# A change to a kernel

A Trainium2 kernel in raw Bass. Each change is traced through the code before it is run; then its result is given, and at the end why.

## The inputs

From the reference program:

~~~python
kernel_name = 'mk_conv_preact_d2_conv_nchw256_b1e158'
_drawn_inputs = setup_inputs
def setup_inputs(seed: int = 0):
    np.random.seed(seed)
    _w = jnp.asarray
    def _rec_inputs():
        import jax
        import jax.numpy as jnp
        _gk = jax.random.key(seed)
        x = -0.000125 + 0.9999 * jax.random.normal(jax.random.fold_in(_gk, 1), (8, 256, 128, 128), jnp.float32)
        return x
    x = _rec_inputs()
    def _L0_conv_setup():
        import jax, jax.numpy as jnp
        import numpy as np
        HEADS = 4
        DIM_HEAD = 32
        EPS = 1e-05
        key = jax.random.key(seed)
        ks = jax.random.split(key, 4)
        B, dim, H, W = (8, 256, 128, 128)
        hidden = HEADS * DIM_HEAD
        x = jax.random.normal(ks[0], (B, dim, H, W), dtype=jnp.float32)
        qkv_w = jax.random.normal(ks[1], (3 * hidden, dim), dtype=jnp.float32) * (1.0 / np.sqrt(dim))
        conv_w = jax.random.normal(ks[2], (dim, hidden), dtype=jnp.float32) * (1.0 / np.sqrt(hidden))
        conv_b = jax.random.normal(ks[3], (dim,), dtype=jnp.float32) * 0.01
        gamma = jnp.ones((dim,), dtype=jnp.float32)
        beta = jnp.zeros((dim,), dtype=jnp.float32)
        return {'x': x, 'qkv_w': qkv_w, 'conv_w': conv_w, 'conv_b': conv_b, 'gamma': gamma, 'beta': beta}
    _L0_conv_all = _L0_conv_setup()
    _L0_conv_in = {k: v for k, v in _L0_conv_all.items() if k in ('qkv_w', 'conv_w', 'conv_b', 'gamma', 'beta', )}
    del _L0_conv_all
    def _L1_conv_setup():
        import jax, jax.numpy as jnp
        import numpy as np
        key = jax.random.key(seed)
        k1, k2, k3, k4 = jax.random.split(key, 4)
        B, C, O, H, W = (32, 256, 256, 56, 56)
        HID = max(C // 16, 8)
        x = jax.random.normal(k1, (B, C, H, W), dtype=jnp.float32)
        w_conv = jax.random.normal(k2, (O, C, 1, 1), dtype=jnp.float32) / np.sqrt(C)
        w_se1 = jax.random.normal(k3, (HID, C), dtype=jnp.float32) / np.sqrt(C)
        w_se_out = jax.random.normal(k4, (O * C, HID), dtype=jnp.float32) / np.sqrt(HID)
        return {'x': x, 'w_conv': w_conv, 'w_se1': w_se1, 'w_se_out': w_se_out}
    _L1_conv_all = _L1_conv_setup()
    _L1_conv_in = {k: v for k, v in _L1_conv_all.items() if k in ('w_conv', 'w_se1', 'w_se_out', )}
    del _L1_conv_all
    return {
        "x": x,
        "L0_conv_qkv_w": _L0_conv_in["qkv_w"],
        "L0_conv_conv_w": _L0_conv_in["conv_w"],
        "L0_conv_conv_b": _L0_conv_in["conv_b"],
        "L0_conv_gamma": _L0_conv_in["gamma"],
        "L0_conv_beta": _L0_conv_in["beta"],
        "L1_conv_w_conv": _L1_conv_in["w_conv"],
        "L1_conv_w_se1": _L1_conv_in["w_se1"],
        "L1_conv_w_se_out": _L1_conv_in["w_se_out"],
    }
def setup_inputs(seed=0):
    import zlib
    import numpy as np
    out = dict(_drawn_inputs(seed))
    spreads = {'L0_conv_gamma': (1.0, 0.6), 'L0_conv_beta': (0.0, 0.1)}
    factors = {'L0_conv_qkv_w': 8.0, 'L0_conv_conv_w': 8.0, 'L0_conv_conv_b': 8.0}
    for name, (base, spread) in spreads.items():
        noise = np.random.default_rng([zlib.crc32(name.encode()), seed]).standard_normal(out[name].shape)
        drawn = base * np.exp(spread * noise) if base else spread * noise
        out[name] = jnp.asarray(drawn.astype(out[name].dtype))
    for name, factor in factors.items():
        out[name] = (out[name] * factor).astype(out[name].dtype)
    return out
~~~

## The kernel

This version passes the check below.

~~~python
import concourse.bass as bass
from concourse import mybir
from contextlib import ExitStack
F32 = mybir.dt.float32
F32R = mybir.dt.float32r
ALU = mybir.AluOpType
ACT = mybir.ActivationFunctionType
AXX = mybir.AxisListType.X
P = 128
HEADS, DH = 4, 32
HID = HEADS * DH
GC = 8
T = 512
NT = T // P
EPS = 1e-5
BIG = 3.0e38
def block_program(nc, x, qkv_w, conv_w, conv_b, gamma, beta, w_conv, w_se1, w_se_out, out):
    B, C, H, W = x.shape
    N = H * W
    NH = C // P
    NCH = N // T
    NPR = NCH // 2
    NQ = NPR // 4
    J = w_se1.shape[0]
    G1 = HID + 1
    x_v = x.rearrange("b (h p) r w -> b p h (r w)", p=P)
    out_v = out.rearrange("b (h p) r w -> b p h (r w)", p=P)
    q_dram = nc.dram_tensor("q_dram", (B, P, N), F32, kind="Internal").ap()
    se_dram = nc.dram_tensor("se_dram", (NH, P, C * J), F32, kind="Internal").ap()
    ctx = ExitStack()
    with ctx:
        def sb(name, shape, dtype=F32):
            return ctx.enter_context(nc.sbuf_tensor(name, shape, dtype))
        def sem(name):
            return ctx.enter_context(nc.semaphore(name))
        x_sb = sb("x_sb", [P, NH, N])
        ident = sb("ident", [P, P])
        ones = sb("ones", [P, P])
        group = sb("group", [P, P])
        headmask = sb("headmask", [P, P])
        powers = sb("powers", [P, NH])
        wqvk = sb("wqvk", [P, 2, NH, 3 * HID], F32R)
        convT = sb("convT", [P, C])
        w1T = sb("w1T", [P, NH, C])
        se1T = sb("se1T", [P, NH, J])
        vecs = sb("vecs", [P, 3, NH])
        work = sb("work", [P, 8 * T])
        e_k = work[:, 0:2 * T].rearrange("p (u n) -> p u n", u=2)
        q_sb = work[:, 2 * T:4 * T].rearrange("p (u a d) -> p u a d", u=2, d=DH)
        qT = work[:, 4 * T:6 * T].rearrange("p (u n) -> p u n", u=2)
        e_kT = work[:, 6 * T:7 * T].rearrange("p (t c) -> p t c", t=NT)
        xn = sb("xn", [P, NH, T])
        xhl = sb("xhl", [P, 2, 2, NH, T], F32R)
        v_sb = sb("v_sb", [P, 2, NT, G1])
        qn = sb("qn", [P, 2, NT, G1])
        qm = sb("qm", [P, NT * HEADS])
        qsum = sb("qsum", [P, NT * HEADS])
        qinv = sb("qinv", [P, 2, NT * HEADS])
        negk = sb("negk", [P, 1])
        negmax = sb("negmax", [P, 2])
        alpha = sb("alpha", [P, 2])
        acc = sb("acc", [P, G1])
        gram = sb("gram", [P, G1])
        bn = sb("bn", [P, NH, NCH, 6])
        mv = sb("mv", [P, NH, 2])
        sm = sb("sm", [P, 24, NH])
        MT = sb("MT", [P, C])
        ctxm = sb("ctxm", [P, P])
        gs = sb("gs", [P, G1])
        pz = sb("pz", [P, C])
        hid = sb("hid", [P, 4, J])
        sq = sb("sq", [P, NH, NCH])
        WB = sb("WB", [P, NH, C])
        WS = sb("WS", [P, 2, NH, C], F32R)
        ql = sb("ql", [P, 2, 2 * T])
        (DEV, SVAR, RR, NB, DELTA, D2, VB, RS, A, TT, CC, SQS, AD, MEAN1, VAR1, DEV1, S1, R1, POOL,
         VEC, DD) = (sm[:, n, :] for n in range(21))
        se_sb = [xhl[:, :, :, :, :].rearrange("p u s h n -> p (u s h n)").bitcast(F32), work[:, :]]
        pooled = pz[:, :].rearrange("p (h c) -> p h c", h=NH)
        wq_raw = work[:, 0:3 * C].rearrange("p (t c) -> p t c", t=3)
        cw_raw = work[:, 3 * C:4 * C].rearrange("p (t c) -> p t c", t=NH)
        w1_raw = work[:, 4 * C:6 * C].rearrange("p (t c) -> p t c", t=NH)
        PS = ctx.enter_context(nc.psum_tensor("PS", [P, 8, T], F32))
        ps_k = PS[:, 0, :]
        ps_qv = [PS[:, 1 + 2 * u:3 + 2 * u, :].rearrange("p a (b c) -> p (a b) c", c=2 * HID)
                 for u in range(2)]
        ps_eT, ps_qT, ps_cg = PS[:, 5, :], PS[:, 6, :], PS[:, 7, :]
        ring = [PS[:, 1 + n, :] for n in range(4)]
        w_in = [sem(f"w_in{n}") for n in range(4)]
        se_out = [sem(f"se_out{n}") for n in range(NH)]
        se_in = [sem(f"se_in{n}") for n in range(NH)]
        pool_step, consts = sem("pool_step"), sem("consts")
        w_tr, w_cp = sem("w_tr"), sem("w_cp")
        x_in = [sem(f"x_in{n}") for n in range(4)]
        out_st = [sem(f"out_st{n}") for n in range(4)]
        q_st = [sem(f"q_st{n}") for n in range(2)]
        q_in = [sem(f"q_in{n}") for n in range(2)]
        sp_passed = sem("sp_passed")
        xh_ready, xl_ready = sem("xh_ready"), sem("xl_ready")
        xn_ready, k_ready, qv_ready = sem("xn_ready"), sem("k_ready"), sem("qv_ready")
        negmax_ready, ek_ready, alpha_ready = sem("negmax_ready"), sem("ek_ready"), sem("alpha_ready")
        q_shift, q_exp, q_inv, qn_ready = sem("q_shift"), sem("q_exp"), sem("q_inv"), sem("qn_ready")
        v_ready, eT_ps, eT_sb = sem("v_ready"), sem("eT_ps"), sem("eT_sb")
        qT_ps, qT_sb, cg_ready, cg_used = sem("qT_ps"), sem("qT_sb"), sem("cg_ready"), sem("cg_used")
        x1h_ready, x1l_ready = sem("x1h_ready"), sem("x1l_ready")
        ring_full, ring_used, sq_done = sem("ring_full"), sem("ring_used"), sem("sq_done")
        s0 = [sem(f"s0_{n}") for n in range(6)]
        s1 = [sem(f"s1_{n}") for n in range(8)]
        s2 = [sem(f"s2_{n}") for n in range(12)]
        block = ctx.enter_context(nc.Block())
        PARTS = ((0, 0), (0, 1), (1, 0))
        RING = 2 * 2 * NCH
        @block.sync
        def _(sp):
            sp.dma_start(wq_raw, qkv_w.rearrange("(t p) c -> p t c", p=P)).then_inc(w_in[0], 16)
            sp.dma_start(cw_raw, conv_w.rearrange("(t p) c -> p t c", p=P)).then_inc(w_in[1], 16)
            sp.dma_start(w1_raw, w_conv.rearrange("(t p) c i j -> p t (c i j)", p=P)).then_inc(w_in[2], 16)
            def load_pair(b, i, u):
                sp.dma_start(x_sb[:, :, bass.ds(i * (8 * T) + u * (2 * T), 2 * T)],
                             x_v[b, :, :, bass.ds(i * (8 * T) + u * (2 * T), 2 * T)]).then_inc(x_in[u], 16)
            with sp.Fori(0, NQ) as i:
                for u in range(4):
                    sp.wait_ge(x_in[u], i * 16)
                    load_pair(0, i, u)
            with nc.allow_non_contiguous_dma("vectors and the squeeze weights, once"):
                for n, v in enumerate((conv_b, gamma, beta)):
                    sp.dma_start(vecs[:, n, :], v.rearrange("(h p) -> p h", p=P)).then_inc(w_in[3], 16)
                    sp.wait_ge(w_in[3], 16 * (n + 1))
                for h in range(NH):
                    sp.dma_start(se1T[:, h, :], w_se1[:, h * P:(h + 1) * P].rearrange("j p -> p j")).then_inc(w_in[3], 16)
                    sp.wait_ge(w_in[3], 16 * (h + 4))
                for h in range(NH):
                    sp.dma_start(se_dram[h].rearrange("p (o j) -> p o j", j=J),
                                 w_se_out.rearrange("(o h p) j -> h p o j", h=NH, p=P)[h]).then_inc(se_out[h], 16)
            def store_pair(b, i, u):
                sp.wait_ge(ring_used, b * RING + i * 16 + (2 * NCH + 4 * (u + 1)) + 3)
                sp.sem_inc(sp_passed, 1)
                sp.wait_ge(out_st[u], b * (NQ * 16) + i * 16)
                sp.sem_inc(sp_passed, 1)
                sp.dma_start(out_v[b, :, :, bass.ds(i * (8 * T) + u * (2 * T), 2 * T)],
                             x_sb[:, :, bass.ds(i * (8 * T) + u * (2 * T), 2 * T)]).then_inc(out_st[u], 16)
            def load_next(b, i, u):
                sp.wait_ge(out_st[u], b * (NQ * 16) + (i + 1) * 16)
                sp.sem_inc(sp_passed, 1)
                sp.wait_ge(x_in[u], b * (NQ * 16) + (i + NQ) * 16)
                sp.sem_inc(sp_passed, 1)
                load_pair(b + 1, i, u)
            def image(b, last):
                with sp.Fori(0, NPR) as i:
                    for u in range(2):
                        sp.wait_ge(qT_sb, b * NCH + i * 2 + u + 1)
                        sp.dma_start(q_dram[b, :, bass.ds(i * (2 * T) + u * T, T)], qT[:, u, :]).then_inc(q_st[u], 16)
                def load_queries(i, u):
                    sp.wait_ge(ring_full, b * RING + i * 8 + u * 4)
                    sp.sem_inc(sp_passed, 1)
                    sp.dma_start(ql[:, u, :], q_dram[b, :, bass.ds(i * (4 * T) + u * (2 * T), 2 * T)])\
                      .then_inc(q_in[u], 16)
                for u in range(2):
                    sp.wait_ge(q_st[u], (b + 1) * (NPR * 16))
                sp.sem_inc(sp_passed, 1)
                for u in range(2):
                    load_queries(0, u)
                sp.wait_ge(s1[0], b + 1)
                sp.sem_inc(sp_passed, 1)
                for h in range(NH):
                    sp.wait_ge(se_out[h], 16)
                    sp.dma_start(se_sb[h], se_dram[h]).then_inc(se_in[h], 16)
                with sp.Fori(1, NPR // 2) as i:
                    for u in range(2):
                        load_queries(i, u)
                if last:
                    with sp.Fori(0, NQ) as i:
                        for u in range(4):
                            store_pair(b, i, u)
                    return
                for u in range(4):
                    store_pair(b, 0, u)
                    if u >= 2:
                        load_next(b, 0, u - 2)
                with sp.Fori(0, NQ - 1) as i:
                    for u in range(4):
                        store_pair(b, i + 1, u)
                        load_next(b, i + (u // 2), (u + 2) % 4)
                for u in range(2, 4):
                    load_next(b, NQ - 1, u)
            with sp.Fori(0, B - 1) as b:
                image(b, False)
            image(B - 1, True)
            for u in range(4):
                sp.wait_ge(out_st[u], B * NQ * 16)
        @block.gpsimd
        def _(pool):
            steps = [0]
            def step(ins):
                steps[0] += 1
                ins.then_inc(pool_step, 1)
                pool.wait_ge(pool_step, steps[0])
            step(nc.gpsimd.memset(ident[:, :], 0.0))
            step(nc.gpsimd.affine_select(out=ident[:, :], in_=ident[:, :], compare_op=ALU.not_equal, fill=1.0,
                                         base=0, pattern=[[-1, P]], channel_multiplier=1))
            step(nc.gpsimd.memset(ones[:, :], 1.0))
            step(nc.gpsimd.memset(powers[:, :], -0.5))
            step(nc.gpsimd.memset(v_sb[:, :, :, HID:G1], 1.0))
            step(nc.gpsimd.memset(qn[:, :, :, HID:G1], 1.0))
            for tile, size, value in ((group, GC, 1.0 / GC), (headmask, DH, float(DH) ** -0.5 / N)):
                step(nc.gpsimd.memset(tile[:, :], value))
                v = tile[:, :].rearrange("p (g s) -> p g s", s=size)
                step(nc.gpsimd.affine_select(out=v, in_=v, compare_op=ALU.is_ge, fill=0.0, base=0,
                                             pattern=[[-size, P // size], [0, size]], channel_multiplier=1))
                step(nc.gpsimd.affine_select(out=v, in_=v, compare_op=ALU.is_ge, fill=0.0, base=size - 1,
                                             pattern=[[size, P // size], [0, size]], channel_multiplier=-1))
            pool.sem_inc(consts, 1)
            with pool.Fori(0, B) as b:
                pool.wait_ge(s0[4], b + 1)
                nc.gpsimd.tensor_tensor(RR, S1, powers[:, :], ALU.pow).then_inc(s0[5], 1)
                c0 = b * NCH
                def low(g, u):
                    pool.wait_ge(xh_ready, g + 1)
                    nc.gpsimd.tensor_tensor(xhl[:, u, 1, :, :], xn[:, :, :], xhl[:, u, 0, :, :].bitcast(F32),
                                            ALU.subtract).then_inc(xl_ready, 1)
                def queries(g, u):
                    pool.wait_ge(q_inv, g + 1)
                    pool.wait_ge(cg_ready, g)
                    nc.gpsimd.tensor_tensor(
                        qn[:, u, :, 0:HID].rearrange("p t (e d) -> p t e d", d=DH),
                        q_sb[:, u, :, :].rearrange("p (t e) d -> p t e d", e=HEADS),
                        qinv[:, u, :].rearrange("p (t e) -> p t e", e=HEADS)[:, :, :, None]
                        .to_broadcast([P, NT, HEADS, DH]), ALU.mult).then_inc(qn_ready, 1)
                low(c0, 0)
                with pool.Fori(0, NPR - 1) as i:
                    low(c0 + i * 2 + 1, 1)
                    queries(c0 + i * 2, 0)
                    low(c0 + i * 2 + 2, 0)
                    queries(c0 + i * 2 + 1, 1)
                low(c0 + (NCH - 1), 1)
                queries(c0 + (NCH - 2), 0)
                queries(c0 + (NCH - 1), 1)
                pool.wait_ge(s1[6], b + 1)
                nc.gpsimd.tensor_tensor(RS, VB, powers[:, :], ALU.pow).then_inc(s1[7], 1)
                pool.wait_ge(s2[4], b + 1)
                nc.gpsimd.tensor_tensor(R1, S1, powers[:, :], ALU.pow).then_inc(s2[5], 1)
                with pool.Fori(0, NPR) as i:
                    for u in range(2):
                        pool.wait_ge(x1h_ready, c0 + i * 2 + u + 1)
                        nc.gpsimd.tensor_tensor(xhl[:, u, 1, :, :], x_sb[:, :, bass.ds(i * (2 * T) + u * T, T)],
                                                xhl[:, u, 0, :, :].bitcast(F32), ALU.subtract).then_inc(x1l_ready, 1)
        @block.scalar
        def _(act):
            def high(g, u):
                act.wait_ge(xn_ready, g + 1)
                act.wait_ge(qv_ready, g)
                nc.scalar.activation(xhl[:, u, 0, :, :], xn[:, :, :], ACT.Copy).then_inc(xh_ready, 1)
            def exp_k(b, g, u):
                act.wait_ge(negmax_ready, g + 1)
                act.wait_ge(eT_ps, g)
                nc.scalar.activation(e_k[:, u, :], ps_k, ACT.Exp, bias=negmax[:, u:u + 1]).then_inc(ek_ready, 1)
                act.wait_ge(cg_used, g)
                nc.scalar.activation(alpha[:, u:u + 1], negmax[:, 1 - u:2 - u], ACT.Exp, scale=-1.0,
                                     bias=negmax[:, u:u + 1]).then_inc(alpha_ready, 1)
            def copy_v(g, u):
                act.wait_ge(q_shift, g + 2)
                act.wait_ge(cg_ready, g)
                nc.scalar.activation(v_sb[:, u, :, 0:HID], ps_qv[u][:, :, HID:2 * HID], ACT.Copy).then_inc(v_ready, 1)
            def exp_q(g, u):
                act.wait_ge(q_shift, g + 2)
                nc.scalar.activation(q_sb[:, u, :, :], q_sb[:, u, :, :], ACT.Exp).then_inc(q_exp, 1)
            def copy_eT(g, u):
                act.wait_ge(eT_ps, g + 2)
                act.wait_ge(cg_ready, g + 1)
                nc.scalar.activation(e_kT[:, :, :], ps_eT.rearrange("p (t c) -> p t c", t=NT), ACT.Copy)\
                  .then_inc(eT_sb, 1)
            def copy_qT(g, u, spilled):
                act.wait_ge(qT_ps, g + 1)
                act.wait_ge(q_st[u], spilled)
                nc.scalar.activation(qT[:, u, :], ps_qT, ACT.Copy).then_inc(qT_sb, 1)
            def image(b):
                c0 = b * NCH
                high(c0, 0)
                high(c0 + 1, 1)
                exp_k(b, c0, 0)
                copy_v(c0, 0)
                exp_q(c0, 0)
                def step(g, u, spilled, more=True):
                    if more:
                        high(g + 1, 1 - u)
                    exp_k(b, g, u)
                    copy_eT(g - 1, 1 - u)
                    copy_v(g, u)
                    copy_qT(g - 1, 1 - u, spilled)
                    exp_q(g, u)
                st0 = b * (NPR * 16)
                with act.Fori(0, NPR - 1) as i:
                    step(c0 + i * 2 + 1, 1, st0 + i * 16)
                    step(c0 + i * 2 + 2, 0, st0 + i * 16)
                step(c0 + (NCH - 1), 1, st0 + (NPR - 1) * 16, False)
                copy_eT(c0 + (NCH - 1), 1)
                copy_qT(c0 + (NCH - 1), 1, st0 + (NPR - 1) * 16)
                act.wait_ge(s1[6], b + 1)
                with act.Fori(0, NPR) as i:
                    for u in range(2):
                        for h in range(NH):
                            n = i * 4 + 2 * u + h
                            act.wait_ge(ring_used, b * RING + n + 4)
                            act.wait_ge(sq_done, b * (2 * NCH) + n)
                            nc.scalar.activation(ps_k, x_sb[:, h, bass.ds(i * (2 * T) + u * T, T)],
                                                 ACT.Square, bias=NB[:, h:h + 1],
                                                 accum_out=sq[:, h, bass.ds(i * 2 + u, 1)]).then_inc(sq_done, 1)
                act.wait_ge(s2[7], b + 1)
                nc.scalar.activation(hid[:, 0, :], ps_qT[:, 8:8 + J], ACT.Exp, scale=-1.0).then_inc(s2[8], 1)
                with act.Fori(0, NPR) as i:
                    for u in range(2):
                        if u == 0:
                            act.wait_ge(s2[9], b + 1)
                        act.wait_ge(ring_full, b * RING + (2 * NCH) + i * 4 + 2 * u + 2)
                        nc.scalar.activation(xhl[:, u, 0, :, :], x_sb[:, :, bass.ds(i * (2 * T) + u * T, T)],
                                             ACT.Copy).then_inc(x1h_ready, 1)
            with act.Fori(0, B) as b:
                image(b)
        @block.tensor
        def _(pe):
            mm = nc.tensor.matmul
            pe.wait_ge(consts, 1)
            for n in range(3):
                pe.wait_ge(w_in[n], 16)
            tr = 0
            for raw_w, blocks in ((wq_raw, 3), (cw_raw, 1), (w1_raw, 2)):
                for h in range(NH):
                    if raw_w is cw_raw:
                        srcs = [cw_raw[:, h, :]]
                    else:
                        srcs = [raw_w[:, t, h * P:(h + 1) * P] for t in range(blocks)]
                    if tr >= 2:
                        pe.wait_ge(w_cp, tr - 1)
                    for t, s in enumerate(srcs):
                        last = nc.tensor.transpose(PS[:, tr % 2, t * P:(t + 1) * P], s, ident[:, :])
                    last.then_inc(w_tr, 1)
                    tr += 1
            pe.wait_ge(w_cp, 6)
            pe.sem_inc(cg_ready, 1)
            pe.sem_inc(eT_ps, 1)
            pe.sem_inc(ring_full, 4)
            def products(g, u):
                pe.wait_ge(xl_ready, g + 1)
                pe.wait_ge(ek_ready, g)
                n = 0
                for h in range(NH):
                    for a, b in PARTS:
                        last = mm(ps_k, wqvk[:, a, h, 2 * HID:3 * HID], xhl[:, u, b, h, :],
                                  start=(n == 0), stop=(n == len(PARTS) * NH - 1))
                        n += 1
                last.then_inc(k_ready, 1)
                pe.wait_ge(v_ready, g)
                for t in range(NT):
                    n = 0
                    for h in range(NH):
                        for a, b in PARTS:
                            last = mm(ps_qv[u][:, t, :], xhl[:, u, a, h, t * P:(t + 1) * P], wqvk[:, b, h, 0:2 * HID],
                                      start=(n == 0), stop=(n == len(PARTS) * NH - 1))
                            n += 1
                last.then_inc(qv_ready, 1)
            def contexts(g, u):
                pe.wait_ge(ek_ready, g + 1)
                pe.wait_ge(eT_sb, g)
                for t in range(NT):
                    last = nc.tensor.transpose(ps_eT[:, t * P:(t + 1) * P], e_k[:, u, t * P:(t + 1) * P], ident[:, :])
                last.then_inc(eT_ps, 1)
                pe.wait_ge(qn_ready, g + 2)
                pe.wait_ge(qT_sb, g)
                for t in range(NT):
                    last = nc.tensor.transpose(ps_qT[:, t * P:(t + 1) * P], qn[:, u, t, 0:HID], ident[:, :])
                last.then_inc(qT_ps, 1)
                pe.wait_ge(cg_used, g + 1)
                for t in range(NT):
                    mm(ps_cg[:, G1:2 * G1], qn[:, u, t, 0:HID], qn[:, u, t, :], start=(t == 0), stop=(t == NT - 1))
                pe.wait_ge(eT_sb, g + 1)
                pe.wait_ge(v_ready, g + 2)
                for t in range(NT):
                    last = mm(ps_cg[:, 0:G1], e_kT[:, t, :], v_sb[:, u, t, :], start=(t == 0), stop=(t == NT - 1))
                last.then_inc(cg_ready, 1)
            with pe.Fori(0, B) as b:
                pe.wait_ge(s0[0], b + 1)
                mm(ps_cg[:, 0:NH], group[:, :], mv[:, :, 0], start=True, stop=True).then_inc(s0[1], 1)
                pe.wait_ge(s0[2], b + 1)
                mm(ps_cg[:, 8:8 + NH], group[:, :], SVAR, start=True, stop=True).then_inc(s0[3], 1)
                c0 = b * NCH
                products(c0, 0)
                with pe.Fori(0, NPR - 1) as i:
                    products(c0 + i * 2 + 1, 1)
                    contexts(c0 + i * 2, 0)
                    products(c0 + i * 2 + 2, 0)
                    contexts(c0 + i * 2 + 1, 1)
                products(c0 + (NCH - 1), 1)
                contexts(c0 + (NCH - 2), 0)
                contexts(c0 + (NCH - 1), 1)
                pe.wait_ge(s1[0], b + 1)
                pe.wait_ge(qT_sb, c0 + NCH)
                mm(ps_qT[:, 0:C], ctxm[:, :], convT[:, :], start=True, stop=True).then_inc(s1[1], 1)
                pe.wait_ge(s1[2], b + 1)
                mm(ps_eT[:, 0:C], gs[:, 0:HID], MT[:, :], start=True, stop=True)
                for h in range(NH):
                    last = mm(ps_qT[:, C + h:C + h + 1], MT[:, h * P:(h + 1) * P], gs[:, HID:G1], start=True, stop=True)
                last.then_inc(s1[3], 1)
                pe.wait_ge(s1[4], b + 1)
                for h in range(NH):
                    last = mm(ps_qT[:, C + 4 + h:C + 5 + h], pz[:, h * P:(h + 1) * P], ones[:, 0:1], start=True, stop=True)
                last.then_inc(s1[5], 1)
                with pe.Fori(0, NPR // 2) as i:
                    for v in range(2):
                        pe.wait_ge(q_in[v], b * (NPR * 8) + i * 16 + 16)
                        for u in range(2):
                            for h in range(NH):
                                n = 2 * u + h
                                pe.wait_ge(ring_used, b * RING + i * 8 + 4 * v + n)
                                mm(ring[n], MT[:, h * P:(h + 1) * P], ql[:, v, u * T:(u + 1) * T],
                                   start=True, stop=True).then_inc(ring_full, 1)
                pe.wait_ge(s2[0], b + 1)
                mm(ps_cg[:, 0:NH], group[:, :], MEAN1, start=True, stop=True).then_inc(s2[1], 1)
                pe.wait_ge(s2[2], b + 1)
                mm(ps_cg[:, 8:8 + NH], group[:, :], SVAR, start=True, stop=True).then_inc(s2[3], 1)
                pe.wait_ge(s2[6], b + 1)
                for h in range(NH):
                    last = mm(ps_qT[:, 8:8 + J], pooled[:, h, :], se1T[:, h, :], start=(h == 0), stop=(h == NH - 1))
                last.then_inc(s2[7], 1)
                pe.wait_ge(s2[9], b + 1)
                for o in range(NH):
                    for h in range(NH):
                        last = mm(ps_cg[:, 16 + o:17 + o], WB[:, h, o * P:(o + 1) * P], VEC[:, h:h + 1],
                                  start=(h == 0), stop=(h == NH - 1))
                last.then_inc(s2[10], 1)
                with pe.Fori(0, NPR) as i:
                    for u in range(2):
                        pe.wait_ge(x1l_ready, c0 + i * 2 + u + 1)
                        for o in range(NH):
                            n = 2 * u + o
                            pe.wait_ge(ring_used, b * RING + (2 * NCH) + i * 4 + n)
                            m = 0
                            for h in range(NH):
                                for a, c in PARTS:
                                    last = mm(ring[n], WS[:, a, h, o * P:(o + 1) * P], xhl[:, u, c, h, :],
                                              start=(m == 0), stop=(m == len(PARTS) * NH - 1))
                                    m += 1
                            last.then_inc(ring_full, 1)
        @block.vector
        def _(dve):
            v_ = nc.vector
            tr = 0
            for dst in (wqvk[:, :, 0, :], wqvk[:, :, 1, :], convT[:, 0:P], convT[:, P:C], w1T[:, 0, :], w1T[:, 1, :]):
                dve.wait_ge(w_tr, tr + 1)
                if tr < 2:
                    for t, c in ((0, 0), (1, 2), (2, 1)):
                        v_.tensor_copy(dst[:, 0, c * HID:(c + 1) * HID], PS[:, tr % 2, t * P:(t + 1) * P])
                    dve.drain()
                    for t, c in ((0, 0), (1, 2), (2, 1)):
                        last = v_.tensor_tensor(dst[:, 1, c * HID:(c + 1) * HID], PS[:, tr % 2, t * P:(t + 1) * P],
                                                dst[:, 0, c * HID:(c + 1) * HID].bitcast(F32), ALU.subtract)
                else:
                    last = v_.tensor_copy(dst, PS[:, tr % 2, 0:dst.shape[1]])
                last.then_inc(w_cp, 1)
                tr += 1
            dve.drain()
            for s, n in ((v_ready, 1), (q_shift, 1), (ring_used, 3), (cg_used, 1)):
                dve.sem_inc(s, n)
            dve.wait_ge(consts, 1)
            dve.wait_ge(w_in[3], 80)
            def stats(b, i, u):
                dve.wait_ge(x_in[u], b * (NQ * 16) + i * 16 + 16)
                for k in range(2):
                    for h in range(NH):
                        v_.bn_stats(bn[:, h, bass.ds(i * 8 + (2 * u + k), 1), :].rearrange("p a s -> p (a s)"),
                                    x_sb[:, h, bass.ds(i * (8 * T) + (2 * u + k) * T, T)])
            def normalise(g, c, u):
                dve.wait_ge(xl_ready, g)
                for h in range(NH):
                    last = v_.tensor_scalar(xn[:, h, :], x_sb[:, h, bass.ds(c, T)], RR[:, h:h + 1],
                                            TT[:, h:h + 1], ALU.mult, ALU.add)
                last.then_inc(xn_ready, 1)
            def maxima(g, u):
                dve.wait_ge(k_ready, g + 1)
                v_.tensor_reduce(negk[:, :], ps_k, axis=AXX, op=ALU.max, negate=True)
                dve.drain()
                dve.wait_ge(alpha_ready, g)
                v_.tensor_tensor(negmax[:, u:u + 1], negmax[:, 1 - u:2 - u], negk[:, :], ALU.min)\
                    .then_inc(negmax_ready, 1)
                dve.wait_ge(qv_ready, g + 2)
                q4 = ps_qv[u][:, :, 0:HID].rearrange("p t (e d) -> p t e d", d=DH)
                qm4 = qm[:, :].rearrange("p (t e) -> p t e", e=HEADS)
                v_.tensor_reduce(qm4, q4, axis=AXX, op=ALU.max)
                dve.drain()
                dve.wait_ge(qn_ready, g)
                v_.tensor_tensor(q_sb[:, u, :, :].rearrange("p (t e) d -> p t e d", e=HEADS), q4,
                                 qm4[:, :, :, None].to_broadcast([P, NT, HEADS, DH]), ALU.subtract)\
                    .then_inc(q_shift, 1)
            def accumulate(g, u):
                dve.wait_ge(cg_ready, g + 2)
                dve.wait_ge(alpha_ready, g + 1)
                v_.scalar_tensor_tensor(acc[:, :], acc[:, :], alpha[:, u:u + 1], ps_cg[:, 0:G1], ALU.mult, ALU.add)
                v_.tensor_tensor(gram[:, :], gram[:, :], ps_cg[:, G1:2 * G1], ALU.add).then_inc(cg_used, 1)
            def sums(g, u):
                dve.wait_ge(q_exp, g + 1)
                v_.tensor_reduce(qsum[:, :], q_sb[:, u, :, :], axis=AXX, op=ALU.add)
                dve.drain()
                v_.reciprocal(qinv[:, u, :], qsum[:, :]).then_inc(q_inv, 1)
            dve.sem_inc(qn_ready, 1)
            dve.sem_inc(qv_ready, 1)
            def final(b, i, u):
                for k in range(2):
                    for h in range(NH):
                        dve.wait_ge(ring_full, b * RING + i * 16 + (2 * NCH + 4 * u + 2 * k + h + 1) + 4)
                        xc = x_sb[:, h, bass.ds(i * (8 * T) + (2 * u + k) * T, T)]
                        v_.scalar_tensor_tensor(xc, ring[2 * k + h], DD[:, h:h + 1], xc, ALU.add, ALU.add)\
                            .then_inc(ring_used, 1)
            def image(b, last):
                c0 = b * NCH
                for u in range(4):
                    stats(b, NQ - 1, u)
                v_.memset(acc[:, :], 0.0)
                v_.memset(gram[:, :], 0.0)
                v_.memset(negmax[:, 1:2], BIG)
                dve.drain()
                for h in range(NH):
                    ins = v_.bn_aggr(mv[:, h, :], bn[:, h, :, :].rearrange("p c s -> p (c s)"))
                ins.then_inc(s0[0], 1)
                dve.drain()
                v_.tensor_scalar(NB, mv[:, :, 0], -1.0, None, ALU.mult)
                dve.wait_ge(s0[1], b + 1)
                v_.tensor_tensor(DEV, mv[:, :, 0], ps_cg[:, 0:NH], ALU.subtract)
                dve.drain()
                v_.tensor_tensor(D2, DEV, DEV, ALU.mult)
                dve.drain()
                v_.tensor_tensor(SVAR, mv[:, :, 1], D2, ALU.add).then_inc(s0[2], 1)
                dve.wait_ge(s0[3], b + 1)
                v_.tensor_scalar(S1, ps_cg[:, 8:8 + NH], EPS, None, ALU.add).then_inc(s0[4], 1)
                v_.tensor_copy(TT, ps_cg[:, 0:NH])
                dve.drain()
                dve.wait_ge(s0[5], b + 1)
                v_.scalar_tensor_tensor(TT, TT, -1.0, RR, ALU.mult, ALU.mult)
                dve.drain()
                normalise(c0, 0, 0)
                normalise(c0 + 1, T, 1)
                maxima(c0, 0)
                sums(c0, 0)
                with dve.Fori(0, NPR - 1) as i:
                    g = c0 + i * 2
                    normalise(g + 2, i * (2 * T) + 2 * T, 0)
                    maxima(g + 1, 1)
                    accumulate(g, 0)
                    sums(g + 1, 1)
                    normalise(g + 3, i * (2 * T) + 3 * T, 1)
                    maxima(g + 2, 0)
                    accumulate(g + 1, 1)
                    sums(g + 2, 0)
                maxima(c0 + (NCH - 1), 1)
                accumulate(c0 + (NCH - 2), 0)
                sums(c0 + (NCH - 1), 1)
                dve.drain()
                accumulate(c0 + (NCH - 1), 1)
                dve.drain()
                v_.reciprocal(DEV[:, 0:1], acc[:, HID:G1])
                v_.tensor_scalar(gs[:, :], gram[:, :], 1.0 / N, None, ALU.mult)
                dve.drain()
                v_.scalar_tensor_tensor(ctxm[:, :], acc[:, 0:HID], DEV[:, 0:1], headmask[:, :], ALU.mult, ALU.mult)\
                    .then_inc(s1[0], 1)
                dve.wait_ge(s1[1], b + 1)
                v_.tensor_copy(MT[:, :], ps_qT[:, 0:C]).then_inc(s1[2], 1)
                dve.wait_ge(s1[3], b + 1)
                v_.tensor_copy(DELTA, ps_qT[:, C:C + NH])
                dve.drain()
                v_.tensor_tensor(pz[:, :], MT[:, :], ps_eT[:, 0:C], ALU.mult).then_inc(s1[4], 1)
                v_.tensor_tensor(D2, DELTA, DELTA, ALU.mult)
                dve.drain()
                dve.wait_ge(s1[5], b + 1)
                v_.tensor_tensor(VAR1, ps_qT[:, C + 4:C + 4 + NH], D2, ALU.subtract)
                dve.drain()
                v_.tensor_scalar(VB, VAR1, 0.0, EPS, ALU.max, ALU.add).then_inc(s1[6], 1)
                v_.tensor_tensor(TT, vecs[:, 0, :], DELTA, ALU.add)
                dve.wait_ge(s1[7], b + 1)
                v_.tensor_tensor(A, RS, vecs[:, 1, :], ALU.mult)
                dve.drain()
                v_.tensor_tensor(TT, vecs[:, 0, :], TT, ALU.subtract)
                v_.tensor_tensor(AD, A, DELTA, ALU.mult)
                dve.drain()
                v_.tensor_tensor(CC, TT, A, ALU.mult)
                v_.tensor_tensor(MEAN1, mv[:, :, 0], AD, ALU.add)
                dve.drain()
                v_.tensor_tensor(CC, CC, vecs[:, 2, :], ALU.add)
                dve.drain()
                v_.tensor_tensor(MEAN1, MEAN1, CC, ALU.add)
                v_.tensor_tensor(D2, AD, AD, ALU.mult)
                with dve.Fori(0, NPR) as i:
                    for u in range(2):
                        for h in range(NH):
                            n = 2 * u + h
                            dve.wait_ge(ring_full, b * RING + i * 4 + n + 5)
                            xc = x_sb[:, h, bass.ds(i * (2 * T) + u * T, T)]
                            v_.scalar_tensor_tensor(xc, ring[n], A[:, h:h + 1], xc, ALU.mult, ALU.add)\
                                .then_inc(ring_used, 1)
                dve.drain()
                dve.wait_ge(s1[6], b + 1)
                ins = v_.tensor_copy(TT, MEAN1)
                ins.then_inc(s2[0], 1)
                dve.wait_ge(sq_done, (b + 1) * (2 * NCH))
                v_.tensor_reduce(SQS, sq[:, :, :], axis=AXX, op=ALU.add)
                dve.drain()
                v_.scalar_tensor_tensor(VAR1, SQS, 1.0 / N, D2, ALU.mult, ALU.subtract)
                dve.wait_ge(s2[1], b + 1)
                v_.tensor_tensor(DEV1, MEAN1, ps_cg[:, 0:NH], ALU.subtract)
                v_.tensor_tensor(VEC, CC, ps_cg[:, 0:NH], ALU.subtract)
                dve.drain()
                v_.tensor_tensor(D2, DEV1, DEV1, ALU.mult)
                dve.drain()
                v_.tensor_tensor(SVAR, VAR1, D2, ALU.add).then_inc(s2[2], 1)
                dve.wait_ge(s2[3], b + 1)
                v_.tensor_scalar(S1, ps_cg[:, 8:8 + NH], EPS, None, ALU.add).then_inc(s2[4], 1)
                dve.wait_ge(s2[5], b + 1)
                v_.tensor_tensor(POOL, DEV1, R1, ALU.mult)
                v_.tensor_tensor(VEC, VEC, R1, ALU.mult)
                dve.drain()
                for h in range(NH):
                    ins = v_.tensor_scalar(pooled[:, h, :], ones[:, :], POOL[:, h:h + 1], None, ALU.mult)
                ins.then_inc(s2[6], 1)
                dve.wait_ge(s2[8], b + 1)
                v_.tensor_scalar(hid[:, 1, :], hid[:, 0, :], 1.0, None, ALU.add)
                dve.drain()
                v_.reciprocal(hid[:, 2, :], hid[:, 1, :])
                dve.drain()
                v_.tensor_tensor(hid[:, 3, :], ps_qT[:, 8:8 + J], hid[:, 2, :], ALU.mult)
                dve.drain()
                for h in range(NH):
                    dve.wait_ge(se_in[h], (b + 1) * 16)
                for j in range(J):
                    for h in range(NH):
                        v_.scalar_tensor_tensor(WB[:, h, :], se_sb[h].rearrange("p (o j) -> p o j", j=J)[:, :, j],
                                                hid[:, 3, j:j + 1], w1T[:, h, :] if j == 0 else WB[:, h, :],
                                                ALU.mult, ALU.add)
                    dve.drain()
                for h in range(NH):
                    v_.tensor_scalar(WS[:, 0, h, :], WB[:, h, :], R1[:, h:h + 1], None, ALU.mult)
                dve.drain()
                for h in range(NH):
                    ins = v_.scalar_tensor_tensor(WS[:, 1, h, :], WB[:, h, :], R1[:, h:h + 1],
                                                  WS[:, 0, h, :].bitcast(F32), ALU.mult, ALU.subtract)
                ins.then_inc(s2[9], 1)
                dve.wait_ge(s2[10], b + 1)
                v_.tensor_tensor(DD, CC, ps_cg[:, 16:16 + NH], ALU.add)
                dve.drain()
                for u in range(4):
                    final(b, 0, u)
                with dve.Fori(0, NQ - 1) as i:
                    for u in range(4):
                        final(b, i + 1, u)
                        if not last:
                            stats(b + 1, i, u)
                dve.drain()
            with dve.Fori(0, NQ - 1) as i:
                for u in range(4):
                    stats(0, i, u)
            with dve.Fori(0, B - 1) as b:
                image(b, False)
            image(B - 1, True)
_INS = ["x", "L0_conv_qkv_w", "L0_conv_conv_w", "L0_conv_conv_b", "L0_conv_gamma", "L0_conv_beta",
        "L1_conv_w_conv", "L1_conv_w_se1", "L1_conv_w_se_out"]
def kernel(**inputs):
    import numpy as _np
    import concourse.bacc as _bacc
    from concourse import mybir as _mybir
    from concourse.bass_utils import run_bass_kernel_spmd as _run
    nc = _bacc.Bacc("TRN2", target_bir_lowering=False, num_devices=1)
    arrays, args = {}, []
    for name in _INS:
        a = _np.ascontiguousarray(inputs[name])
        arrays[f"in_{name}"] = a
        args.append(nc.dram_tensor(f"in_{name}", a.shape, _mybir.dt.from_np(a.dtype), kind="ExternalInput").ap())
    shape = arrays["in_x"].shape
    args.append(nc.dram_tensor("out_x2", shape, _mybir.dt.float32, kind="ExternalOutput").ap())
    block_program(nc, *args)
    r = _run(nc, [arrays], core_ids=[0])
    return r.results[0]["out_x2"]
~~~

## The check

Each version is built for the chip and then run in the instruction-level simulator with its race detector on. The run must end, and the outputs must be finite and agree with the reference within bounds. A version can fail by a data race, a semaphore race, a deadlock, NaN or inf, wrong values, a read of memory that it has not written, or a refusal by the build. The simulator fills memory that was never written with NaN and refuses most reads of bytes that still belong to an earlier tile.

## Change 1, to the kernel above

~~~diff
--- before.py
+++ after.py
@@ -103,6 +103,7 @@
         v_ready, eT_ps, eT_sb = sem("v_ready"), sem("eT_ps"), sem("eT_sb")
         qT_ps, qT_sb, cg_ready, cg_used = sem("qT_ps"), sem("qT_sb"), sem("cg_ready"), sem("cg_used")
         x1h_ready, x1l_ready = sem("x1h_ready"), sem("x1l_ready")
+        x1_used = sem("x1_used")
         ring_full, ring_used, sq_done = sem("ring_full"), sem("ring_used"), sem("sq_done")
         s0 = [sem(f"s0_{n}") for n in range(6)]
         s1 = [sem(f"s1_{n}") for n in range(8)]
@@ -241,9 +242,11 @@
                 nc.gpsimd.tensor_tensor(R1, S1, powers[:, :], ALU.pow).then_inc(s2[5], 1)
                 with pool.Fori(0, NPR) as i:
                     for u in range(2):
-                        pool.wait_ge(x1h_ready, c0 + i * 2 + u + 1)
-                        nc.gpsimd.tensor_tensor(xhl[:, u, 1, :, :], x_sb[:, :, bass.ds(i * (2 * T) + u * T, T)],
-                                                xhl[:, u, 0, :, :].bitcast(F32), ALU.subtract).then_inc(x1l_ready, 1)
+                        for h in range(NH):
+                            pool.wait_ge(x1h_ready, c0 * 2 + i * 4 + 2 * u + h + 1)
+                            nc.gpsimd.tensor_tensor(xhl[:, u, 1, h, :], x_sb[:, h, bass.ds(i * (2 * T) + u * T, T)],
+                                                    xhl[:, u, 0, h, :].bitcast(F32), ALU.subtract)\
+                              .then_inc(x1l_ready, 1)
         @block.scalar
         def _(act):
             def high(g, u):
@@ -309,11 +312,15 @@
                 nc.scalar.activation(hid[:, 0, :], ps_qT[:, 8:8 + J], ACT.Exp, scale=-1.0).then_inc(s2[8], 1)
                 with act.Fori(0, NPR) as i:
                     for u in range(2):
-                        if u == 0:
-                            act.wait_ge(s2[9], b + 1)
-                        act.wait_ge(ring_full, b * RING + (2 * NCH) + i * 4 + 2 * u + 2)
-                        nc.scalar.activation(xhl[:, u, 0, :, :], x_sb[:, :, bass.ds(i * (2 * T) + u * T, T)],
-                                             ACT.Copy).then_inc(x1h_ready, 1)
+                        for h in range(NH):
+                            if u == h == 0:
+                                act.wait_ge(s2[9], b + 1)
+                            if h == 0:
+                                act.wait_ge(x1_used, c0 + i * 2 + u + 1)
+                            else:
+                                act.wait_ge(ring_full, b * RING + (2 * NCH) + i * 4 + 2 * u + 2)
+                            nc.scalar.activation(xhl[:, u, 0, h, :], x_sb[:, h, bass.ds(i * (2 * T) + u * T, T)],
+                                                 ACT.Copy).then_inc(x1h_ready, 1)
             with act.Fori(0, B) as b:
                 image(b)
         @block.tensor
@@ -339,6 +346,7 @@
             pe.sem_inc(cg_ready, 1)
             pe.sem_inc(eT_ps, 1)
             pe.sem_inc(ring_full, 4)
+            pe.sem_inc(x1_used, 2)
             def products(g, u):
                 pe.wait_ge(xl_ready, g + 1)
                 pe.wait_ge(ek_ready, g)
@@ -429,17 +437,18 @@
                 last.then_inc(s2[10], 1)
                 with pe.Fori(0, NPR) as i:
                     for u in range(2):
-                        pe.wait_ge(x1l_ready, c0 + i * 2 + u + 1)
                         for o in range(NH):
-                            n = 2 * u + o
-                            pe.wait_ge(ring_used, b * RING + (2 * NCH) + i * 4 + n)
-                            m = 0
-                            for h in range(NH):
-                                for a, c in PARTS:
-                                    last = mm(ring[n], WS[:, a, h, o * P:(o + 1) * P], xhl[:, u, c, h, :],
-                                              start=(m == 0), stop=(m == len(PARTS) * NH - 1))
-                                    m += 1
-                            last.then_inc(ring_full, 1)
+                            pe.wait_ge(ring_used, b * RING + (2 * NCH) + i * 4 + 2 * u + o)
+                        for h in range(NH):
+                            pe.wait_ge(x1l_ready, c0 * 2 + i * 4 + 2 * u + h + 1)
+                            for o in range(NH):
+                                for m, (a, c) in enumerate(PARTS):
+                                    last = mm(ring[2 * u + o], WS[:, a, h, o * P:(o + 1) * P], xhl[:, u, c, h, :],
+                                              start=(h == 0 and m == 0), stop=(h == NH - 1 and m == len(PARTS) - 1))
+                                if h == NH - 1:
+                                    last.then_inc(ring_full, 1)
+                                elif o == NH - 1:
+                                    last.then_inc(x1_used, 1)
         @block.vector
         def _(dve):
             v_ = nc.vector
@@ -461,7 +470,6 @@
             for s, n in ((v_ready, 1), (q_shift, 1), (ring_used, 3), (cg_used, 1)):
                 dve.sem_inc(s, n)
             dve.wait_ge(consts, 1)
-            dve.wait_ge(w_in[3], 80)
             def stats(b, i, u):
                 dve.wait_ge(x_in[u], b * (NQ * 16) + i * 16 + 16)
                 for k in range(2):
@@ -555,6 +563,7 @@
                 dve.drain()
                 accumulate(c0 + (NCH - 1), 1)
                 dve.drain()
+                dve.wait_ge(w_in[3], 80)
                 v_.reciprocal(DEV[:, 0:1], acc[:, HID:G1])
                 v_.tensor_scalar(gs[:, :], gram[:, :], 1.0 / N, None, ALU.mult)
                 dve.drain()
~~~

### Trace

1. Hunks in order.
 - New semaphore `x1_used`.
 - Pool, last phase: the low-part subtract is split per `h`, with two `x1h_ready` waits and two `x1l_ready` increments per tile.
 - Act, last phase: the high-part copy is split per `h`. `h == 0` waits on `x1_used`, `h == 1` on `ring_full`.
 - PE prologue: `pe.sem_inc(x1_used, 2)`.
 - PE, last phase: both `ring_used` waits come first, the loops swap to `h` outside and `o` inside, `x1_used` is incremented at `h == 0, o == 1` and `ring_full` at `h == 1`.
 - Vector: `dve.wait_ge(w_in[3], 80)` moves from before the first `stats` into `image`, after the last `accumulate`.

 Constants: N = 16384, NCH = 32, NPR = 16, NH = 2, RING = 128, B = 8, J = 16.

2. New name and operands. `x1_used` is created before the block and uses one more semaphore. The list comes to roughly 75, against 256 in hardware. Pool's operands become `[P, T]` slices in SBUF: an F32R output, a float32 `x_sb` slice and a bitcast slice. No PSUM is involved, so Pool is allowed them. Act copies SBUF to SBUF with dtypes as before. `c0 * 2` multiplies a loop expression by an integer, the same form as `(b + 1) * (2 * NCH)`. Nothing here gives the build cause to refuse.

3. Counts of `x1h_ready` and `x1l_ready`. Act increments the first twice per tile, 64 per image, and Pool waits for `c0 * 2 + i * 4 + 2 * u + h + 1`.
 - b=0, i=0, u=0: 1, then 2. With u=1: 3, 4.
 - i=7, u=1: 31, 32.
 - i=15, u=1: 63, 64.
 - b=1 starts at 65, and 64 increments stand before it.

 PE's waits on `x1l_ready` use the same formula, and Pool posts one increment per `h`. Each semaphore has one producing engine, so a value can be met only by the matching piece. Both agree.

4. Is the `h == 0` half of a buffer overwritten while PE still reads the tile from two tiles earlier? Let t = 2i + u. Act waits `x1_used >= c0 + t + 1`. The prologue gives 2 and each tile adds 1.
 - t=0 and t=1 need 1 and 2: met by the prologue.
 - t=2 needs 3: tile 0 must have posted.
 - t=16 needs 17: tiles 0 to 14 must have posted.
 - t=31 needs 32: tiles 0 to 29 must have posted.
 - b=1, t=0 needs 33, and 2 + 32 = 34 stand.

 The post sits on the last matmul of `h == 0, o == 1`. The Trainium skill's TensorE page says that matmuls start and complete in program order, so the post covers all six `h == 0` matmuls of that tile. Those include `c == 1`, the low part. Pool's write of `xhl[:, u, 1, 0, :]` follows `x1h_ready`, itself after Act's wait, so the low part is covered too. PE's `x1l_ready` wait had also followed Pool's read of the old high half. Closed by `last.then_inc(x1_used, 1)`.

5. The same question for `h == 1`. Act waits `ring_full >= b * 128 + 64 + 2t + 2`. The prologue adds 4, the first ring loop adds 64 and each tile of this phase adds 2, so the value with tiles 0..k complete is b*128 + 68 + 2(k + 1). For t=2 the wait is 70: tile 0 complete. For t=31 it is 128: tiles 0..29 complete. `ring_full` is posted only at `h == NH - 1`, and o=1's post ends every read of the tile. The old buffer is free.

6. Does the lost `ring_full` wait at `h == 0` uncover something at the start of the phase? `xhl` still holds `se_sb[0]` and `x_sb` is rewritten by the vector ring loop. Act passes `act.wait_ge(s2[9], b + 1)` under `u == h == 0`, before any copy. `s2[9]` is posted by the vector engine after the WB loop has read `se_sb` with a `dve.drain()` behind it, and after the whole first ring loop. Act's later copies follow in its in-order queue, u=1 included. That wait is enough for both tensors.

7. PE accumulation. `ring[2u]` and `ring[2u + 1]` are different banks, 1+2u and 2+2u, so two groups open at once do not share a zero region. Per bank the order is three matmuls at h=0, `start` on the first, then three at h=1, `stop` on the last: the same six products in the same order as before. Another bank's `start` in between clears only its own bits. Values are unchanged.

8. PSUM reuse. PE waits `ring_used` for b*128 + 64 + 4i + 2u and that plus 1 before the first matmul. With 3 added in the prologue, value q means that piece q-4 of the sequence has been consumed. At t=2 the waits are 68 and 69: final pieces 0 and 1 consumed, exactly banks 1 and 2. At t=0 they are 64 and 65, covering the last trip of the first ring loop's banks 1 and 2. Both banks are free before either `start`.

9. Could the hoisted wait or the split copies close a circle? PE tile t needs finals of tile t-2, which need `ring_full` of tile t-2, already posted in PE order. Act tile t needs PE tile t-2; Pool needs Act's piece, and PE needs Pool's piece of the same tile. Every dependence goes back in the sequence. The first finals need DD, after `s2[10]`, posted by PE before this loop. No cycle.

10. In-place finals. `final` writes `x_sb[:, h]` once ring o=h is full. That post follows PE's wait for the `h == 1` low piece, so Act and Pool have finished reading both `x_sb` halves of the tile. In the next image `high` waits `xn_ready`, posted by the vector engine after the last final, hence after PE's last read of `xhl`. Cross-image reuse is ordered.

11. The moved wait. What did it protect? `vecs` (three DMAs) and `se1T` (two), 5 * 16 = 80. First reads of `vecs`: `TT = vecs[:, 0, :] + DELTA`, then `RS * vecs[:, 1, :]`, both later in `image` than the new position. `se1T` is read by PE after `s2[6]`, posted by a vector instruction after the wait. No earlier reader appears: `stats`, `normalise`, `maxima` and `accumulate` use none of these. The SP queue issues the loads before its image code and depends on nothing from the vector engine there, so the wait ends. SP itself waits between the five DMAs, so 80 means all have landed. In later images the wait is met at once. The `dve.drain()` before it still separates the last `accumulate` from `reciprocal`.

12. Weighing. The riskiest new access is Act's write of `xhl[:, u, 0, 0, :]` before the older tile's `h == 1` matmuls have ended. It is closed by the `x1_used` post on the last `h == 0` matmul, whose count was checked at both ends and across images. The late `w_in[3]` wait still precedes every reader. No fault was found, so the forecast is that the version passes.

Verdict before the run: it passes the check (chance of passing: 92 in 100).

### Result

The version passed the check.

## Why change 1 passed

A near version deadlocked:

~~~text
DeadlockException: Deadlock detected!
simulate(): machine quiescent with 18 timeline(s) still parked — deadlock:
  Core 0: PE waits for PL, PL waits for ACT, ACT waits for PE.
  The program has branches, so an instruction said to be still to come may never run.
  Core 0: PE is stuck at I-1424 (Matmult, kernel.py:442): x1l_ready (Sem145) is 0 and must be >= 1. PL I-708 (TensorTensor, kernel.py:247) would add 1, but comes 1 instruction after I-3194, where PL is stuck; 3 more instructions would add to it.
  Core 0: PL is stuck at I-3194 (FusedRegOps, just before kernel.py:247): x1h_ready (Sem144) is 0 and must be >= 1. ACT I-1002 (Activation, kernel.py:319) would add 1, but 
~~~

From that version to this one:

~~~diff
--- before.py
+++ after.py
@@ -316,5 +316,8 @@
                             if u == h == 0:
                                 act.wait_ge(s2[9], b + 1)
-                            act.wait_ge(x1_used, c0 * 2 + i * 4 + 2 * u + h + 1)
+                            if h == 0:
+                                act.wait_ge(x1_used, c0 + i * 2 + u + 1)
+                            else:
+                                act.wait_ge(ring_full, b * RING + (2 * NCH) + i * 4 + 2 * u + 2)
                             nc.scalar.activation(xhl[:, u, 0, h, :], x_sb[:, h, bass.ds(i * (2 * T) + u * T, T)],
                                                  ACT.Copy).then_inc(x1h_ready, 1)
@@ -344,4 +347,5 @@
             pe.sem_inc(eT_ps, 1)
             pe.sem_inc(ring_full, 4)
+            pe.sem_inc(x1_used, 2)
             def products(g, u):
                 pe.wait_ge(xl_ready, g + 1)
@@ -446,5 +450,4 @@
                                 elif o == NH - 1:
                                     last.then_inc(x1_used, 1)
-                        pe.sem_inc(x1_used, 1)
         @block.vector
         def _(dve):
~~~

The easiest place to break is the first trip of the last phase. Act must fill the first tile before PE has read anything, yet Act now waits on `x1_used`, which PE posts only after consuming a tile's `h == 0` half. The line that opens the loop is `pe.sem_inc(x1_used, 2)`, one credit for each of the two `u` buffers. Act's first waits of 1 and 2 are met by it, and tile 2 needs 3, which means tile 0 has been posted. For `h == 1`, `ring_full` of 66 is met by 68 standing (4 from the prologue, 64 from the first ring loop).

The near version had no such credit: its Act waited `c0 * 2 + i * 4 + 2 * u + h + 1`, which is 1 at the start, while PE's first post lay behind `x1l_ready`. The message shows that ring: PE stuck at `x1l_ready` 0, must be 1; PL stuck at `x1h_ready` 0, must be 1; ACT waiting for PE. The text is cut before Act's semaphore is named, but the code leaves only `x1_used`: the other wait before that first copy is on `s2[9]`, and PE had already passed its own wait on the same value.

The deciding rule comes from the code and the message: a wait needs an increment that does not depend on it. Buffer reuse also rests on the Trainium skill's statement that matmuls complete in program order.

The trace in hindsight. The forecast was right. Step 4 decided it: "The prologue gives 2 and each tile adds 1" gives waits of 1 and 2 met at once, 3 after tile 0 and 32 after tiles 0 to 29, as recounted. Step 5's 70 and 128 against `ring_full` and step 8's 68 and 69 against `ring_used` also recount correctly. Step 9 closed the circle that the near version ran into. The result settles, for the simulator, the doubts over the operands of the split copies and the late `w_in[3]` wait. The chip was not run.

To carry over. When a change makes a producer wait on a new "buffer used" semaphore, count its first waits against increments that need none of that producer's output, then check that the initial credit meets the first waits of as many uses as there are buffers.
